# A change to a kernel

A Trainium2 kernel in raw Bass. Each change is traced through the code before it is run; then its result is given, and at the end why.

## The inputs

From the reference program:

~~~python
kernel_name = 'mk_lm_tower_d1_tok_ids512_r4_755688'
~~~

The reference program's inputs, by name, type and shape:

~~~text
x: int32 [32, 512]
L0_tok_pos_table: float32 [512, 128]
L0_tok_nest_table: float32 [16, 128]
L0_tok_seg_table: float32 [8, 128]
L0_tok_W: float32 [384, 128]
L0_attn_qkv_w: float32 [384, 128]
L0_attn_qkv_b: float32 [384]
L0_attn_out_w: float32 [128, 128]
L0_attn_out_b: float32 [128]
L0_ffn_gate_w: float32 [4, 128]
L0_ffn_thr_w: float32 [1, 128]
L0_ffn_fc1_w: float32 [4, 128, 128]
L0_ffn_lora_A: float32 [4, 128, 16]
L0_ffn_lora_B: float32 [4, 16, 128]
L0_ffn_fc2_w: float32 [4, 128, 128]
~~~

## The kernel

This version passes the check below. Parts that the changes do not touch are left out, as marked.

~~~python
from contextlib import ExitStack
import concourse.bass as bass
from concourse import mybir
ALU = mybir.AluOpType
ACT = mybir.ActivationFunctionType
AX = mybir.AxisListType
F32 = mybir.dt.float32
BF16 = mybir.dt.bfloat16
I32 = mybir.dt.int32
P = 128
NSEQ, S = 32, 512
NT = S // P
NH, HC = 8, 16
NE, NR = 4, 16
Q = 32
NNEST, NSEG = 16, 8
SEGROW = 64
HOT = 96
STK = 6 * HC
KROWS = STK + 3 * NH
SLOTS = 16
WREP = 1
TILES = NH * NT
MSTART = 8
RING, MIX = 3, 4
U = 4
HB, H2 = 5, 2
PE_ORDER = [("max", 0), ("scores", 0), ("product", 0), ("scores", 1), ("max", 1), ("values", 0)]
PRODUCTS = [
    ("project", -2), ("embed", 4), ("fc1_3", -3), ("low", -3), ("none", None), ("xn2T", -2), ("out", -3), ("gates", -2),
    ("turn_gates", -2), ("fc1_0", -2), ("fc1_1", -2), ("mT", 1), ("q", 4), ("fc1_2", -2), ("k", 4), ("v", 4),
]
BESIDE = (3, 7, 11)
ACT_WORK = [
    (1, 2, "qk", 3, 0), (2, 2, "relu", -3, 3), (3, 1, "qk", 3, 1), (4, 0, "ctx", -1, 1), (5, 2, "xn2T", -2, 0),
    (8, 0, "gates", -2, 0), (9, 0, "gate_exp", -2, 0), (9, 1, "relu", -2, 0), (10, 1, "relu", -2, 1),
    (12, 0, "rT", 4, 0), (12, 0, "mT", 1, 0), (12, 0, "ctx", 0, 0), (12, 1, "wT", -2, 0), (13, 1, "relu", -2, 2),
    (15, 2, "v", 4, 0),
]
DVE_WORK = [
    (0, 1, "add_attention", -2, 0), (1, 0, "stats2", -2, 0), (1, 1, "stats2", -2, 1), (2, 0, "moments2", -2, 0),
    (2, 1, "add_pos", 4, 0), (3, 0, "stats1", 4, 0), (3, 1, "stats1", 4, 1), (4, 0, "weigh", -3, 0),
    (5, 0, "moments1", 4, 0), (6, 1, "finish", -3, 0), (7, 1, "invert_den", -1, 0),
    (8, 1, "gate", -2, 0), (9, 1, "gate", -2, 1), (10, 0, "gate", -2, 2), (10, 0, "gate", -2, 3),
    (13, 0, "add_qk", 4, 0), (15, 0, "add_qk", 4, 1), (15, 2, "hot", 5, 0),
]
POOL_WORK = [
    ("scale", 3, 0), ("add_bias", 3, 0), ("scale", 3, 1), ("rstd2", -2, 0), ("norm2", -2, 0),
    ("second", 3, 0), ("residual", 3, 0), ("third", 3, 0), ("rstd1", 4, 0),
    ("second", 3, 1), ("residual", 3, 1), ("third", 3, 1), ("normalise", -1, 0), ("v", 3, 0),
]
SP_WORK = [
    ("piece", 3, (0, 0)), ("piece", 3, (1, 0)), ("den_out", -1, 1), ("piece", 3, (0, 1)), ("den_in", -1, 0),
    ("piece", 3, (0, 2)), ("ids", 5, 0), ("out", -3, 0), ("piece", 3, (1, 1)), ("rden_out", -1, 0), ("piece", 3, (1, 2)),
    ("rden_in", -1, 0), ("rstd_out", 4, 0), ("den_out", 0, 0), ("max_in", 1, 0), ("weights_out", -2, 0),
    ("rstd_in", 4, 0), ("weights_in", -2, 0), ("stack", 3, 0), ("stack", 3, 1),
]
SP_FILL = [
    ("ids", 5, 0), ("piece", 3, (0, 0)), ("piece", 3, (1, 0)), ("piece", 3, (0, 1)), ("piece", 3, (0, 2)),
    ("piece", 3, (1, 1)), ("rstd_out", 4, 0), ("rstd_in", 4, 0), ("piece", 3, (1, 2)), ("stack", 3, 0), ("stack", 3, 1),
    ("max_in", 1, 0),
]
POOL_FILL = [
    ("add_bias", 3, 0), ("scale", 3, 0), ("scale", 3, 1), ("rstd1", 4, 0),
    ("second", 3, 0), ("residual", 3, 0), ("third", 3, 0), ("second", 3, 1), ("residual", 3, 1), ("third", 3, 1), ("v", 3, 0),
]
EPS = 1e-5
QSCALE = HC ** -0.5
STACK = [(0, 0, 3), (3 * HC, 1, 2), (5 * HC, 2, 1)]
def tower(nc, x, posT, catT, consts, ident, tokW, qkvT, qkb, bv, ob, woT, wo_q, gateT, fc1T, loA, loBT, fc2T, out):
    ids_dram = nc.dram_tensor("ids_dram", (NSEQ, 2, S), BF16, kind="Internal").ap()
    stack_dram = nc.dram_tensor("stack_dram", (2, 2, HC, 3, NH, S), BF16, kind="Internal").ap()
    den_dram = nc.dram_tensor("den_dram", (NH, S), F32, kind="Internal").ap()
    rden_dram = nc.dram_tensor("rden_dram", (2, 4, 2, S), F32, kind="Internal").ap()
    rstd_dram = nc.dram_tensor("rstd_dram", (NT, P), F32, kind="Internal").ap()
    w_dram = nc.dram_tensor("w_dram", (NE, WREP, S), F32, kind="Internal").ap()
    with ExitStack() as ctx:
        def sb(name, shape, dt=F32):
            return ctx.enter_context(nc.sbuf_tensor(name, shape, dt))
        def sem(name):
            return ctx.enter_context(nc.semaphore(name))
        sc = ctx.enter_context(nc.psum_tensor("sc", [P, RING, S], F32))
        pv = ctx.enter_context(nc.psum_tensor("pv", [P, S], F32))
        mix = ctx.enter_context(nc.psum_tensor("mix", [P, MIX, S], F32))
        def aux(name, n=NT):
            bank = mix[:, (3 * [p for p, _ in PRODUCTS].index(name) + 1) % MIX]
            return bank if n == 1 else bank.rearrange("p (j n) -> p j n", j=n)
        def max_bank(m):
            return mix[:, (3 * ((MSTART + m // 2) % SLOTS) + 2 * (m % 2)) % MIX]
        probs = sb("probs", [P, 8, 2, S])
        posT_sb = probs[:, 6, 0, :]
        fc2T_sb = probs[:, 6, 1, :].rearrange("p (e n) -> p e n", e=NE)
        catT_sb = sb("catT_sb", [P, HOT])
        const_sb = sb("const_sb", [P, 4 + NH])
        id32 = sb("id32", [P, P])
        id16 = sb("id16", [P, P], BF16)
        tokW_sb = sb("tokW_sb", [P, 3, P])
        qkb_sb = sb("qkb_sb", [P, 2])
        qb_sb = sb("qb_sb", [P, 1])
        bv_sb = sb("bv_sb", [P, 1])
        ob_sb = sb("ob_sb", [1, P])
        ones_sb = sb("ones_sb", [1, P])
        woT_sb = sb("woT_sb", [P, P])
        wo_q_sb = sb("wo_q_sb", [P, P])
        gateT_sb = sb("gateT_sb", [P, Q])
        fc1T_sb = sb("fc1T_sb", [P, NE, P])
        loA_sb = sb("loA_sb", [P, NE, Q])
        loBT_sb = sb("loBT_sb", [P, NE, Q])
        exp_w = sb("exp_w", [P, P])
        posW = sb("posW", [P, NT, P])
        obias = sb("obias", [P, P])
        table = sb("table", [HOT, 4, P], BF16)
        posQK = sb("posQK", [P, 2, S])
        posV = sb("posV", [P, NT, P])
        minus_half = sb("minus_half", [P, NT])
        eps_sb = sb("eps_sb", [P, NT])
        after = sb("after", [P, 1])
        xf, opens, closes, zeros, delta, depth, lowest = (probs[0:NSEQ, i // 2, i % 2, :] for i in range(7))
        xi, segi = (probs[0:NSEQ, 4, i, :].bitcast(I32) for i in range(2))
        ids_sb = sb("ids_sb", [NSEQ, 2, S], BF16)
        tab = [probs[0:HOT, 5, 0, :], probs[0:HOT, 5, 1, :], probs[0:HOT, 7, 0, :], probs[0:HOT, 7, 1, :]]
        tab16 = probs[0:HOT, 3, 1, :].bitcast(BF16).rearrange("p (i n) -> p i n", i=2)
        ids_b = sb("ids_b", [HOT, S], BF16)
        onehot = sb("onehot", [HOT, S], BF16)
        h_sb = sb("h_sb", [P, NT, P])
        hb_sb = sb("hb_sb", [P, HB, NT, P])
        bn1 = sb("bn1", [P, NT, 6])
        mv1 = sb("mv1", [P, NT, 2])
        ve1 = sb("ve1", [P, NT])
        rstd1 = sb("rstd1", [P, 2, NT])
        rstdb = sb("rstdb", [P, S])
        v32 = sb("v32", [P, NT, NH, HC])
        qk32 = sb("qk32", [P, 2, S])
        qkr = sb("qkr", [P, 2, S])
        pieces = sb("pieces", [P, 2, 3, S], BF16)
        vals = sb("vals", [P, U, NT, NH, Q])
        qstk = sb("qstk", [P, U, NH, S], BF16)
        kstk = sb("kstk", [P, U, NH, S], BF16)
        negmax = sb("negmax", [P, NH, NT])
        mres = sb("mres", [P, NT, NH])
        mpc = sb("mpc", [P, NT, 3, NH], BF16)
        mT = sb("mT", [3 * NH, S], BF16)
        ctx_sb = sb("ctx_sb", [P, 2, 2, S])
        den = sb("den", [P, Q])
        rden = sb("rden", [P, Q])
        rdenb = sb("rdenb", [P, 2, S])
        ctxh = sb("ctxh", [P, 2, S])
        ctxn = sb("ctxn", [P, S])
        h2 = sb("h2", [P, H2, NT, P])
        bn2 = sb("bn2", [P, NT, 6])
        mv2 = sb("mv2", [P, NT, 2])
        ve2 = sb("ve2", [P, NT])
        rstd2 = sb("rstd2", [P, NT])
        xn2 = sb("xn2", [P, NT, P])
        xn2T = sb("xn2T", [P, S])
        gat = sb("gat", [P, P])
        lmax = sb("lmax", [P, NT])
        lsub = sb("lsub", [P, NT, 5])
        lexp = sb("lexp", [P, NT, 5])
        gden = sb("gden", [P, NT, 2])
        grec = sb("grec", [P, NT, 2])
        gsm = sb("gsm", [P, NT, NE])
        gad = sb("gad", [P, NT, NE])
        gsel = sb("gsel", [P, NT, NE])
        wsum = sb("wsum", [P, NT])
        wsafe = sb("wsafe", [P, NT])
        wrec = sb("wrec", [P, NT])
        wts = sb("wts", [P, 2 * NT, NE])
        turned = sb("turned", [Q + NT, P])
        wT, rT = turned[0:NT * NE, :], turned[Q:Q + NT, :]
        wrow = sb("wrow", [P, S])
        hid = sb("hid", [P, NE, S])
        low = sb("low", [P, S])
        centre = hid[:, 0, 384:512]
        qkvT_sb = hid[:, 0, 0:384].rearrange("p (i n) -> p i n", i=3)
        qkvC = hid[:, 1, 0:384].rearrange("p (i n) -> p i n", i=3)
        posWT = hid[:, 2, :]
        catWT = hid[:, 3, 0:HOT]
        out_sb = sb("out_sb", [P, NT, P])
        s_x = sem("s_x")
        s_emb_w = sem("s_emb_w")
        s_w = sem("s_w")
        s_heads = sem("s_heads")
        s_set = sem("s_set")
        s_setmm = sem("s_setmm")
        s_setcp = sem("s_setcp")
        s_idset = sem("s_idset")
        s_qb = sem("s_qb")
        s_table = sem("s_table")
        s_idsout = sem("s_idsout")
        s_const = sem("s_const")
        s_pconst = sem("s_pconst")
        s_ids = sem("s_ids")
        s_hot = sem("s_hot")
        s_embmm, s_h, s_hb = sem("s_embmm"), sem("s_h"), sem("s_hb")
        s_bn1, s_mv1, s_ve1, s_rstd1 = (sem(n) for n in ("s_bn1", "s_mv1", "s_ve1", "s_rstd1"))
        s_rstdout, s_rstdin = sem("s_rstdout"), sem("s_rstdin")
        s_rTmm, s_rT = sem("s_rTmm"), sem("s_rT")
        s_centre, s_foldmm, s_fold, s_fold2mm, s_pos = (sem(n) for n in ("s_centre", "s_foldmm", "s_fold", "s_fold2mm", "s_pos"))
        s_raw, s_scaled = sem("s_raw"), sem("s_scaled")
        s_v32, s_vpos = sem("s_v32"), sem("s_vpos")
        s_qmm, s_kmm, s_vmm = sem("s_qmm"), sem("s_kmm"), sem("s_vmm")
        s_qk32 = sem("s_qk32")
        s_v = sem("s_v")
        s_pc0, s_res0, s_pc1, s_pc2 = sem("s_pc0"), sem("s_res0"), sem("s_pc1"), sem("s_pc2")
        s_pcout = [sem(f"s_pcout{a}") for a in "qk"]
        s_stk = [sem(f"s_stk{a}") for a in "qk"]
        s_mxmm, s_max = sem("s_mxmm"), sem("s_max")
        s_mp = sem("s_mp")
        s_mTmm, s_mT, s_mrow = sem("s_mTmm"), sem("s_mT"), sem("s_mrow")
        s_score, s_exp, s_pv, s_ctx = sem("s_score"), sem("s_exp"), sem("s_pv"), sem("s_ctx")
        s_denout, s_denin, s_rden, s_rdout = sem("s_denout"), sem("s_denin"), sem("s_rden"), sem("s_rdout")
        s_rdin = [sem(f"s_rdin{g}") for g in range(2)]
        s_ctxh, s_ctxn = sem("s_ctxh"), sem("s_ctxn")
        s_zrow = sem("s_zrow")
        s_projmm, s_h2 = sem("s_projmm"), sem("s_h2")
        s_bn2, s_mv2, s_ve2, s_rstd2, s_xn2 = sem("s_bn2"), sem("s_mv2"), sem("s_ve2"), sem("s_rstd2"), sem("s_xn2")
        s_hc2 = sem("s_hc2")
        s_xn2Tmm, s_xn2T = sem("s_xn2Tmm"), sem("s_xn2T")
        s_gat, s_turnmm = sem("s_gat"), sem("s_turnmm")
        s_gatmm = sem("s_gatmm")
        s_gate = sem("s_gate")
        s_gexp = sem("s_gexp")
        s_wTmm, s_wT, s_wout, s_win = sem("s_wTmm"), sem("s_wT"), sem("s_wout"), sem("s_win")
        s_fc1mm, s_hid = sem("s_fc1mm"), sem("s_hid")
        s_lomm, s_low = sem("s_lomm"), sem("s_low")
        s_outmm, s_out, s_store = sem("s_outmm"), sem("s_out"), sem("s_store")
        def upto(eng, s, b, per=1, k=None):
            k = per if k is None else k
            if isinstance(b, int):
                value = min(per * b + k, per * NSEQ)
                if value > 0:
                    eng.wait_ge(s, value)
            else:
                eng.wait_ge(s, b * per + k)
        def ring_free(eng, s, b, i):
            upto(eng, s, b, TILES, i - RING + 1 if i >= RING else min(i - 1, 0))
        def runs(b):
            return not isinstance(b, int) or 0 <= b < NSEQ
        def steps(eng, step):
            for t in range(-5, NSEQ + 3):
                step(t, t % U)
        block = ctx.enter_context(nc.Block())
        @block.sync
        def _(sp):
            sp.dma_start(xi, x).then_inc(s_x, 16)
            for dst, src in [(posT_sb, posT), (tokW_sb[:], tokW), (catT_sb[:], catT), (const_sb[:], consts), (id32[:], ident)]:
                sp.dma_start(dst, src).then_inc(s_emb_w, 16)
            sp.wait_ge(s_idset, 2)
            sp.dma_start(ids_dram, ids_sb[:]).then_inc(s_idsout, 16)
            for g in range(2):
                sp.dma_start(rden_dram[g, :, 1 - g], zeros[0:4, :]).then_inc(s_zrow, 16)
            sp.wait_ge(s_idsout, 16)
            sp.wait_ge(s_zrow, 32)
            def load_ids(b):
                upto(sp, s_hot, b - 1)
                sp.dma_start(ids_b[0:SEGROW, :], ids_dram[b, 0].partition_broadcast(SEGROW)).then_inc(s_ids, 16)
                sp.dma_start(ids_b[SEGROW:HOT, :], ids_dram[b, 1].partition_broadcast(HOT - SEGROW)).then_inc(s_ids, 16)
            def store_piece(b, side, p):
                upto(sp, (s_pc0, s_pc1, s_pc2)[p], b, 2, side + 1)
                if p == 0:
                    upto(sp, s_stk[side], b - 2, 48)
                sp.dma_start(stack_dram[b % 2, side, :, p].rearrange("c h s -> h c s"),
                             pieces[:, side, p, :]).then_inc(s_pcout[side], 16)
            def load_qstack(b, u):
                upto(sp, s_pcout[0], b, 48)
                upto(sp, s_score, b - U, TILES)
                for row, p, n in STACK:
                    sp.dma_start(qstk[row:row + n * HC, u, :, :],
                                 stack_dram[b % 2, 0, :, p].unsqueeze(1).broadcast_to([HC, n, NH, S])).then_inc(s_stk[0], 16)
            def load_kstack(b, u):
                upto(sp, s_pcout[1], b, 48)
                upto(sp, s_score, b - U, TILES)
                for row, _, n in STACK:
                    sp.dma_start(kstk[row:row + n * HC, u, :, :], stack_dram[b % 2, 1, :, 0:n]).then_inc(s_stk[1], 16)
            def store_den(b, g, u):
                upto(sp, s_ctx, b, 2, g + 1)
                upto(sp, s_denin, b - 1, 16)
                row = (HC, 0)[g]
                sp.dma_start(den_dram[4 * g:4 * g + 4], ctx_sb[row:P:Q, u % 2, g, :]).then_inc(s_denout, 16)
            def store_weights(b):
                upto(sp, s_wT, b)
                upto(sp, s_win, b - 1, 16)
                for r in range(WREP):
                    sp.dma_start(w_dram[:, r].rearrange("e (j n) -> j e n", n=P), wT).then_inc(s_wout, 16)
            def load_max(b, u):
                upto(sp, s_mT, b)
                sp.dma_start(qstk[STK:KROWS, u, :, :],
                             mT[:].unsqueeze(1).broadcast_to([3 * NH, NH, S])).then_inc(s_mrow, 16)
            def load_den(b):
                upto(sp, s_denout, b, 32)
                upto(sp, s_rden, b - 1)
                sp.dma_start(den[:], den_dram.rearrange("h (k s) -> (h k) s", s=Q)).then_inc(s_denin, 16)
            def store_rden(b):
                for g in range(2):
                    upto(sp, s_rdin[g], b - 1, 16)
                upto(sp, s_rden, b)
                for g in range(2):
                    sp.dma_start(rden_dram[g, :, g].rearrange("q (k s) -> q k s", s=Q),
                                 rden[64 * g:64 * g + 64, :]).then_inc(s_rdout, 16)
            def load_rden(b):
                for g in range(2):
                    upto(sp, s_ctxh, b - 1, 2, g + 1)
                    if g == 0:
                        upto(sp, s_rdout, b, 32)
                    sp.dma_start(rdenb[:, g, :],
                                 rden_dram[g].rearrange("q a s -> (q a) s").unsqueeze(1).broadcast_to([8, HC, S])
                                 ).then_inc(s_rdin[g], 16)
            def store_rstd(b):
                upto(sp, s_rT, b)
                upto(sp, s_rstdin, b - 1, 16)
                sp.dma_start(rstd_dram, rT).then_inc(s_rstdout, 16)
            def load_rstd(b):
                upto(sp, s_scaled, b - 1, 2)
                upto(sp, s_rstdout, b, 16)
                sp.dma_start(rstdb[:], rstd_dram.rearrange("j p -> (j p)").partition_broadcast(P)).then_inc(s_rstdin, 16)
            def load_weights(b):
                upto(sp, s_low, b - 1)
                upto(sp, s_wout, b, 16 * WREP)
                sp.dma_start(wrow[:], w_dram.rearrange("e r s -> (e r) s").unsqueeze(1).broadcast_to([NE * WREP, Q // WREP, S])
                             ).then_inc(s_win, 16)
            def store_out(b):
                upto(sp, s_out, b)
                sp.dma_start(out[b].rearrange("(j p) d -> p j d", p=P), out_sb[:]).then_inc(s_store, 16)
            work = {
                "ids": lambda b, u, _: load_ids(b),
                "piece": lambda b, u, part: store_piece(b, *part),
                "stack": lambda b, u, side: (load_qstack, load_kstack)[side](b, u),
                "den_in": lambda b, u, _: load_den(b),
                "rden_out": lambda b, u, _: store_rden(b),
                "rden_in": lambda b, u, _: load_rden(b),
                "weights_in": lambda b, u, _: load_weights(b),
                "max_in": lambda b, u, _: load_max(b, u),
                "den_out": lambda b, u, g: store_den(b, g, u),
                "weights_out": lambda b, u, _: store_weights(b),
                "out": lambda b, u, _: store_out(b),
                "rstd_out": lambda b, u, _: store_rstd(b),
                "rstd_in": lambda b, u, _: load_rstd(b),
            }
            def step(t, u):
                for name, ahead, part in (SP_FILL if t < -1 else SP_WORK):
                    if runs(t + ahead):
                        work[name](t + ahead, (u + ahead) % U, part)
            nc.disable_value_cache = True
            steps(sp, step)
            nc.disable_value_cache = False
            sp.wait_ge(s_store, 16 * NSEQ)
        @block.gpsimd
        def _(pool):
            for v in range(U):
                pool.memset(vals[:, v, :, 0:4, HC:Q], 1.0).then_inc(s_pconst, 1)
                pool.memset(vals[:, v, :, 4:NH, 0:HC], 1.0).then_inc(s_pconst, 1)
            def rstd(b, mv, ve, rs, s_mv, s_ve, s_rs):
                upto(pool, s_mv, b, NT)
                pool.tensor_tensor(ve[:], mv[:, :, 1], eps_sb[:], ALU.add).then_inc(s_ve, 1)
                upto(pool, s_ve, b)
                pool.tensor_tensor(rs, ve[:], minus_half[:], ALU.pow).then_inc(s_rs, 1)
            def rstd_first(b):
                upto(pool, s_v, b - 2, 2)
                upto(pool, s_rTmm, b - 2)
                rstd(b, mv1, ve1, rstd1[:, b % 2], s_mv1, s_ve1, s_rstd1)
            def rstd_second(b):
                upto(pool, s_xn2, b - 1)
                rstd(b, mv2, ve2, rstd2[:], s_mv2, s_ve2, s_rstd2)
            def add_bias(b, u):
                upto(pool, s_h, b)
                upto(pool, s_h2, b - HB)
                pool.tensor_tensor(hb_sb[:, b % HB], h_sb[:], obias[:].unsqueeze(1).broadcast_to([P, NT, P]),
                                   ALU.add).then_inc(s_hb, 1)
            def residual(b, side):
                upto(pool, s_pc0, b, 2, side + 1)
                pool.tensor_tensor(qkr[:, side, :], qk32[:, side, :], pieces[:, side, 0, :],
                                   ALU.subtract).then_inc(s_res0, 1)
            def second(b, side):
                upto(pool, s_pc0, b, 2, side + 1)
                upto(pool, s_pcout[side], b - 1, 48)
                pool.tensor_tensor(pieces[:, side, 1, :], qk32[:, side, :], pieces[:, side, 0, :],
                                   ALU.subtract).then_inc(s_pc1, 1)
            def norm2(b, u):
                upto(pool, s_mv2, b, NT)
                upto(pool, s_xn2Tmm, b - 1)
                pool.tensor_tensor(xn2[:], h2[:, b % H2], mv2[:, :, 0:1].broadcast_to([P, NT, P]),
                                   ALU.subtract).then_inc(s_hc2, 1)
                upto(pool, s_rstd2, b)
                upto(pool, s_hc2, b)
                pool.tensor_tensor(xn2[:], xn2[:], rstd2[:].unsqueeze(2).broadcast_to([P, NT, P]),
                                   ALU.mult).then_inc(s_xn2, 1)
            def third(b, side):
                upto(pool, s_pc1, b, 2, side + 1)
                upto(pool, s_res0, b, 2, side + 1)
                upto(pool, s_pcout[side], b - 1, 48)
                pool.tensor_tensor(pieces[:, side, 2, :], qkr[:, side, :], pieces[:, side, 1, :],
                                   ALU.subtract).then_inc(s_pc2, 1)
            def scale(b, side):
                upto(pool, s_rstdin, b, 16)
                upto(pool, s_raw, b, 2, side + 1)
                pool.tensor_tensor(qk32[:, side, :], qk32[:, side, :], rstdb[:], ALU.mult).then_inc(s_scaled, 1)
            def value(b, u):
                upto(pool, s_v32, b)
                if b == 0:
                    pool.wait_ge(s_pos, 3)
                pool.tensor_tensor(v32[:], v32[:], posV[:].rearrange("p j (h c) -> p j h c", h=NH),
                                   ALU.add).then_inc(s_vpos, 1)
                upto(pool, s_vpos, b)
                upto(pool, s_rstd1, b)
                upto(pool, s_pv, b - U, 8)
                for g, col in ((0, 0), (1, HC)):
                    pool.tensor_tensor(vals[:, u, :, 4 * g:4 * g + 4, col:col + HC], v32[:, :, 4 * g:4 * g + 4],
                                       rstd1[:, b % 2].unsqueeze(2).unsqueeze(3).broadcast_to([P, NT, 4, HC]),
                                       ALU.mult).then_inc(s_v, 1)
            def normalise(b, u):
                for g in range(2):
                    upto(pool, s_rdin[g], b, 16)
                    pool.tensor_tensor(ctxh[:, g, :], ctx_sb[:, u % 2, g, :], rdenb[:, g, :],
                                       ALU.mult).then_inc(s_ctxh, 1)
                upto(pool, s_ctxh, b, 2)
                upto(pool, s_projmm, b - 1)
                pool.tensor_tensor(ctxn[:], ctxh[:, 0, :], ctxh[:, 1, :], ALU.add).then_inc(s_ctxn, 1)
            pool.wait_ge(s_setcp, 4)
            pool.wait_ge(s_const, 3)
            work = {
                "rstd1": lambda b, u, _: rstd_first(b),
                "rstd2": lambda b, u, _: rstd_second(b),
                "scale": lambda b, u, side: scale(b, side),
                "v": lambda b, u, _: value(b, u),
                "residual": lambda b, u, side: residual(b, side),
                "second": lambda b, u, side: second(b, side),
                "third": lambda b, u, side: third(b, side),
                "norm2": lambda b, u, _: norm2(b, u),
                "add_bias": lambda b, u, _: add_bias(b, u),
                "normalise": lambda b, u, _: normalise(b, u),
            }
            def step(t, u):
                for name, ahead, part in (POOL_FILL if t < -1 else POOL_WORK):
                    if runs(t + ahead):
                        work[name](t + ahead, (u + ahead) % U, part)
            steps(pool, step)
        @block.scalar
        def _(act):
            weights = [(qkvT_sb, qkvT), (loBT_sb[:], loBT), (fc2T_sb, fc2T), (bv_sb[:], bv), (ob_sb[:], ob), (woT_sb[:], woT),
                       (qkb_sb[:], qkb), (wo_q_sb[:], wo_q), (gateT_sb[:], gateT),
                       (fc1T_sb[:], fc1T), (loA_sb[:], loA)]
            for dst, src in weights:
                act.dma_start(dst, src).then_inc(s_w, 16)
            act.wait_ge(s_w, 16 * len(weights))
            act.mul(qb_sb[:], qkb_sb[:, 0:1], QSCALE).then_inc(s_qb, 1)
            act.wait_ge(s_qb, 1)
            act.wait_ge(s_foldmm, 1)
            act.copy(posWT, sc[:, 0]).then_inc(s_fold, 1)
            act.wait_ge(s_foldmm, 2)
            act.copy(catWT, sc[:, 1, 0:HOT]).then_inc(s_fold, 1)
            act.wait_ge(s_foldmm, 3)
            act.mul(qkvC[:, 0], sc[:, 2, 0:P], QSCALE).then_inc(s_fold, 1)
            act.copy(qkvC[:, 1:3], sc[:, 2, P:3 * P].rearrange("p (i n) -> p i n", i=2)).then_inc(s_fold, 1)
            for side in range(2):
                act.wait_ge(s_fold2mm, 2 + side)
                act.copy(posQK[:, side, :], sc[:, 1 + side]).then_inc(s_pos, 1)
            act.wait_ge(s_fold2mm, 4)
            act.copy(posV[:], pv[:].rearrange("p (j n) -> p j n", j=NT)).then_inc(s_pos, 1)
            def fill_heads():
                act.copy(kstk[STK:KROWS, 0, :, :],
                         const_sb[STK:KROWS, 4:4 + NH].unsqueeze(2).broadcast_to([3 * NH, NH, S])).then_inc(s_const, 1)
                act.wait_ge(s_const, 4)
                for u in range(1, U):
                    act.dma_start(kstk[STK:KROWS, u, :, :], kstk[STK:KROWS, 0, :, :]).then_inc(s_heads, 16)
            def exp(b, i):
                c = i // 2
                upto(act, s_score, b, TILES, i + 1)
                if i % 8 == 0:
                    upto(act, s_pv, b, 8, 2 * (c // 4) - 2)
                act.activation(probs[:, c % 8, i % 2], sc[:, i % RING], ACT.Exp).then_inc(s_exp, 1)
            def copy_qk(b, side):
                upto(act, s_scaled, b, 2, side + 1)
                act.activation(qk32[:, side, :], qk32[:, side, :], ACT.Identity,
                               bias=(qb_sb[:], qkb_sb[:, 1:2])[side]).then_inc(s_qk32, 1)
                upto(act, s_qk32, b, 2, side + 1)
                upto(act, s_pcout[side], b - 1, 48)
                act.copy(pieces[:, side, 0, :], qk32[:, side, :]).then_inc(s_pc0, 1)
            def copy_v(b):
                upto(act, s_vmm, b)
                upto(act, s_v, b - 1, 2)
                act.copy(v32[:], aux("v", 1).rearrange("p (j h c) -> p j h c", j=NT, h=NH)).then_inc(s_v32, 1)
            def copy_mT(b):
                upto(act, s_mTmm, b)
                upto(act, s_mrow, b - 1, 16)
                act.copy(mT[:], aux("mT", 1)[0:3 * NH]).then_inc(s_mT, 1)
            def copy_ctx(b, g, u):
                upto(act, s_pv, b, 8, 4 * g + 4)
                upto(act, s_ctxh, b - 2, 2, g + 1)
                upto(act, s_denout, b - 2, 32)
                act.copy(ctx_sb[:, u % 2, g, :], pv[:]).then_inc(s_ctx, 1)
            def copy_xn2T(b):
                upto(act, s_xn2Tmm, b)
                upto(act, s_fc1mm, b - 1, NE)
                act.copy(xn2T[:], aux("xn2T", 1)).then_inc(s_xn2T, 1)
            def copy_gates(b):
                upto(act, s_gatmm, b)
                upto(act, s_turnmm, b - 1)
                act.copy(gat[:], aux("gates", 1)[:, 0:P]).then_inc(s_gat, 1)
            def gate_exp(b):
                upto(act, s_gate, b, 13, 3)
                upto(act, s_gate, b - 1, 13, 7)
                act.activation(lexp[:], lsub[:], ACT.Exp).then_inc(s_gexp, 1)
            def copy_wT(b):
                upto(act, s_wTmm, b)
                upto(act, s_wout, b - 1, 16 * WREP)
                act.copy(wT, aux("mT", 1)[Q:Q + NT * NE, 0:P]).then_inc(s_wT, 1)
            def copy_rT(b):
                upto(act, s_rTmm, b)
                upto(act, s_rstdout, b - 1, 16)
                act.copy(rT, aux("mT", 1)[2 * Q:2 * Q + NT, 0:P]).then_inc(s_rT, 1)
            def relu(b, e):
                upto(act, s_fc1mm, b, NE, e + 1)
                upto(act, s_lomm, b - 1)
                act.activation(hid[:, e, :], aux(f"fc1_{e}", 1), ACT.Relu).then_inc(s_hid, 1)
# ... lines 516 to 527 left out
            def step(t, u):
                for c in range(SLOTS):
                    if t == -4 and c == 13:
                        fill_heads()
                    for place in range(3):
                        for name, ahead, part in [w[2:] for w in ACT_WORK if w[:2] == (c, place)]:
                            if runs(t + ahead):
                                work[name](t + ahead, (u + ahead) % U, part)
                        if place < 2 and runs(t):
                            exp(t, 2 * c + place)
            steps(act, step)
        @block.tensor
        def _(pe):
# ... lines 541 to 564 left out
            def fold_positions():
                pe.wait_ge(s_setcp, 4)
                for side in range(2):
                    pe.matmul(sc[:, 1 + side], qkvC[:, side], posWT, start=True, stop=True).then_inc(s_fold2mm, 1)
                for j in range(NT):
                    mm = pe.matmul(pv[:, j * P:(j + 1) * P], posWT[:, j * P:(j + 1) * P], qkvC[:, 2], start=True, stop=True)
                mm.then_inc(s_fold2mm, 1)
# ... lines 572 to 598 left out
            def scores(b, m, u):
                h, j = m // NT, m % NT
                if m == 0:
                    for side in range(2):
                        upto(pe, s_stk[side], b, 48)
                pe.matmul(max_bank(m), qstk[0:STK, u, h, j * P:(j + 1) * P],
                          kstk[0:STK, u, h, :], start=True, stop=True).then_inc(s_mxmm, 1)
            def embed(b):
                upto(pe, s_hot, b)
                for j in range(NT):
                    mm = pe.matmul(aux("embed")[:, j, :], onehot[:, j * P:(j + 1) * P], table[:, 0], start=True, stop=True)
                mm.then_inc(s_embmm, 1)
            def turn(b, name, src, ready, n_ready, signal):
                upto(pe, ready, b, n_ready)
                for j in range(NT):
                    mm = pe.transpose(aux(name)[:, j, :], src[:, j, :], id32[:])
                mm.then_inc(signal, 1)
            def qk(b, side):
                upto(pe, s_hot, b)
                if b == 0:
                    pe.wait_ge(s_table, 2)
                pe.matmul(aux("qk"[side], 1), table[:, 1 + side], onehot[:], start=True, stop=True).then_inc((s_qmm, s_kmm)[side], 1)
            def v(b):
                upto(pe, s_hot, b)
                for j in range(NT):
                    mm = pe.matmul(aux("v")[:, j, :], onehot[:, j * P:(j + 1) * P], table[:, 3], start=True, stop=True)
                mm.then_inc(s_vmm, 1)
            def turn_max(b):
                upto(pe, s_mp, b, 4)
                for j in range(NT):
                    mm = pe.matmul(aux("mT")[0:3 * NH, j, :], mpc[:, j].rearrange("p a h -> p (a h)"), id16[:],
                                   start=True, stop=True)
                mm.then_inc(s_mTmm, 1)
            def project(b):
                upto(pe, s_ctxn, b)
                for j in range(NT):
                    mm = pe.matmul(aux("project")[:, j, :], ctxn[:, j * P:(j + 1) * P], wo_q_sb[:], start=True, stop=True)
                mm.then_inc(s_projmm, 1)
            def gates(b):
                upto(pe, s_xn2T, b)
                for j in range(NT):
                    mm = pe.matmul(aux("gates", 1)[Q * j:Q * j + Q, 0:P], gateT_sb[:], xn2T[:, j * P:(j + 1) * P],
                                   start=True, stop=True)
                mm.then_inc(s_gatmm, 1)
            def turn_gates(b):
                upto(pe, s_gat, b)
                pe.transpose(aux("turn_gates", 1)[:, 0:P], gat[:], id32[:]).then_inc(s_turnmm, 1)
            def fc1(b, e):
                upto(pe, s_xn2T, b)
                pe.matmul(aux(f"fc1_{e}", 1), fc1T_sb[:, e, :], xn2T[:], start=True, stop=True).then_inc(s_fc1mm, 1)
            def low_rank(b):
                upto(pe, s_hid, b, NE)
                for e in range(NE):
                    mm = pe.matmul(aux("low", 1)[Q * e:Q * e + Q], loA_sb[:, e, :], hid[:, e, :], start=True, stop=True)
                mm.then_inc(s_lomm, 1)
            def turn_weights(b):
                upto(pe, s_gate, b, 13)
                pe.matmul(aux("mT", 1)[Q:2 * Q, 0:P], wts[:].rearrange("p j e -> p (j e)"), id32[:],
                          start=True, stop=True).then_inc(s_wTmm, 1)
            def turn_rstd(b):
                upto(pe, s_rstd1, b)
                pe.matmul(aux("mT", 1)[2 * Q:2 * Q + NT, 0:P], rstd1[:, b % 2], id32[:],
                          start=True, stop=True).then_inc(s_rTmm, 1)
            def experts_out(b):
                upto(pe, s_low, b)
                for j in range(NT):
                    mm = pe.matmul(aux("out")[:, j, :], low[:, j * P:(j + 1) * P], exp_w[:], start=True, stop=True)
                mm.then_inc(s_outmm, 1)
# ... lines 667 to 683 left out
            def mix_user(t, n):
                t, c, kind = t + n // (3 * SLOTS), n // 3 % SLOTS, n % 3
                if kind == 1:
                    name, ahead = PRODUCTS[c]
                    if name == "none":
                        return -1, (s_h, 1, 1)
                    if name == "mT" and runs(t - 2):
                        return t - 2, (s_wT, 1, 1)
                    if name == "mT" and not runs(t + 1):
                        return t + 4, (s_rT, 1, 1)
                    return t + ahead, products[name][1]
                return t + (2 if c >= MSTART else 1), (s_max, TILES, 2 * ((c - MSTART) % SLOTS) + kind // 2 + 1)
            def mix_free(t, n):
                for before in range(n - MIX, -6 * SLOTS, -MIX):
                    b, (read, per, k) = mix_user(t, before)
                    if runs(b):
                        upto(pe, read, b, per, k)
                        return
            def row_tile(t, u, c, i):
                ahead = 2 if c >= MSTART else 1
                if runs(t + ahead):
                    mix_free(t, 3 * c + 2 * i)
                    scores(t + ahead, 2 * ((c - MSTART) % SLOTS) + i, (u + ahead) % U)
# ... lines 707 to 747 left out
        def _(dve):
            n_set = [0]
            def link(ins):
                n_set[0] += 1
                ins.then_inc(s_set, 1)
                dve.wait_ge(s_set, n_set[0])
# ... lines 754 to 782 left out
            def cut_table(a, b):
                n = (b - a) * P
                full, second, third, first = (x[:, 0:n] for x in tab)
                low16, mid16 = tab16[:, 0, 0:n], tab16[:, 1, 0:n]
                link(dve.tensor_copy(low16, full))
                link(dve.tensor_tensor(second, full, low16, ALU.subtract))
                link(dve.tensor_copy(mid16, second))
                link(dve.tensor_tensor(third, second, mid16, ALU.subtract))
                link(dve.tensor_scalar(first, low16, const_sb[0:HOT, 1:2], None, ALU.mult))
                link(dve.scalar_tensor_tensor(full, mid16, const_sb[0:HOT, 2:3], first, ALU.mult, ALU.add))
                dve.scalar_tensor_tensor(table[:, a:b].rearrange("p i n -> p (i n)"), third, const_sb[0:HOT, 3:4], full,
                                         ALU.mult, ALU.add).then_inc(s_table, 1)
            def copy_weights():
                dve.wait_ge(s_setmm, 3)
                dve.tensor_copy(exp_w[:], mix[:, 2, 0:P]).then_inc(s_setcp, 1)
                dve.wait_ge(s_setmm, 4)
                dve.tensor_copy(obias[:], pv[:, 0:P]).then_inc(s_setcp, 1)
            def cut_folded():
                dve.wait_ge(s_table, 1)
                dve.wait_ge(s_fold2mm, 1)
                dve.tensor_copy(tab[0][:, 0:3 * P], sc[0:HOT, 0, 0:3 * P]).then_inc(s_setcp, 1)
                dve.wait_ge(s_setcp, 5)
                cut_table(1, 4)
            dve.wait_ge(s_setcp, 2)
            cut_table(0, 1)
            def hot(b):
                upto(dve, s_ids, b, 32)
                upto(dve, s_embmm, b - 1)
                upto(dve, s_vmm, b - 1)
                dve.tensor_scalar(onehot[:], ids_b[:], const_sb[0:HOT, 0:1], None, ALU.is_equal).then_inc(s_hot, 1)
            def add_pos(b):
                upto(dve, s_embmm, b)
                upto(dve, s_hb, b - 1)
                upto(dve, s_bn1, b - 1, NT)
                dve.tensor_tensor(h_sb[:], aux("embed"), posW[:], ALU.add).then_inc(s_h, 1)
            def add_qk(b, side):
                upto(dve, (s_qmm, s_kmm)[side], b)
                if b == 0:
                    dve.wait_ge(s_pos, 2)
                upto(dve, s_pc1, b - 1, 2, side + 1)
                upto(dve, s_res0, b - 1, 2, side + 1)
                dve.tensor_tensor(qk32[:, side, :], aux("qk"[side], 1), posQK[:, side, :], ALU.add).then_inc(s_raw, 1)
            def stats(b, src, bn, s_src, s_bn, half):
                upto(dve, s_src, b)
                for j in (2 * half, 2 * half + 1):
                    dve.bn_stats(bn[:, j, :], src[:, j, :]).then_inc(s_bn, 1)
            def moments(b, bn, mv, s_bn, s_mv):
                upto(dve, s_bn, b, NT)
                dve.memset(after[:], 0.0)
                for j in range(NT):
                    dve.bn_aggr(mv[:, j, :], bn[:, j, :]).then_inc(s_mv, 1)
            def row_max(b, m):
                upto(dve, s_mxmm, b, 32, m + 1)
                dve.tensor_reduce(negmax[:, m // NT, m % NT:m % NT + 1], max_bank(m), AX.X, ALU.max,
                                  negate=True).then_inc(s_max, 1)
            def cut_max(b):
                nm = negmax[:].rearrange("p h j -> p j h")
                upto(dve, s_max, b, 32)
                upto(dve, s_mTmm, b - 1)
                dve.tensor_copy(mpc[:, :, 0, :], nm).then_inc(s_mp, 1)
                upto(dve, s_mp, b, 4, 1)
                dve.tensor_tensor(mres[:], nm, mpc[:, :, 0, :], ALU.subtract).then_inc(s_mp, 1)
                upto(dve, s_mp, b, 4, 2)
                dve.tensor_copy(mpc[:, :, 1, :], mres[:]).then_inc(s_mp, 1)
                upto(dve, s_mp, b, 4, 3)
                dve.tensor_tensor(mpc[:, :, 2, :], mres[:], mpc[:, :, 1, :], ALU.subtract).then_inc(s_mp, 1)
            def invert_den(b):
                upto(dve, s_denin, b, 16)
                upto(dve, s_rdout, b - 1, 16)
                dve.reciprocal(rden[:], den[:]).then_inc(s_rden, 1)
            def add_attention(b, u):
                upto(dve, s_projmm, b)
                upto(dve, s_hb, b)
                upto(dve, s_hc2, b - H2)
                dve.tensor_tensor(h2[:, b % H2], aux("project"), hb_sb[:, b % HB], ALU.add).then_inc(s_h2, 1)
            def gate_first(b):
                upto(dve, s_turnmm, b)
                logit = aux("turn_gates", 1)[:, 0:P].rearrange("p (j q) -> p j q", q=Q)
                dve.tensor_reduce(lmax[:], logit[:, :, 0:NE], AX.X, ALU.max).then_inc(s_gate, 1)
                dve.tensor_scalar(lsub[:, :, NE:NE + 1], logit[:, :, NE:NE + 1], -1.0, 87.0,
                                  ALU.mult, ALU.min).then_inc(s_gate, 1)
                upto(dve, s_gate, b, 13, 1)
                dve.tensor_tensor(lsub[:, :, 0:NE], logit[:, :, 0:NE], lmax[:].unsqueeze(2).broadcast_to([P, NT, NE]),
                                  ALU.subtract).then_inc(s_gate, 1)
            def gate_second(b):
                upto(dve, s_gexp, b)
                dve.tensor_reduce(gden[:, :, 0:1], lexp[:, :, 0:NE], AX.X, ALU.add).then_inc(s_gate, 1)
                dve.tensor_scalar(gden[:, :, 1:2], lexp[:, :, NE:NE + 1], 1.0, None, ALU.add).then_inc(s_gate, 1)
                upto(dve, s_gate, b, 13, 5)
                dve.reciprocal(grec[:], gden[:]).then_inc(s_gate, 1)
                upto(dve, s_gate, b, 13, 6)
                dve.tensor_tensor(gsm[:], lexp[:, :, 0:NE], grec[:, :, 0:1].broadcast_to([P, NT, NE]),
                                  ALU.mult).then_inc(s_gate, 1)
                upto(dve, s_gate, b, 13, 7)
                dve.scalar_tensor_tensor(gad[:], grec[:, :, 1:2].broadcast_to([P, NT, NE]), -1.0 / NE, gsm[:],
                                         ALU.mult, ALU.add).then_inc(s_gate, 1)
            def gate_third(b):
                upto(dve, s_gate, b, 13, 8)
                dve.tensor_scalar(gsel[:], gad[:], 0.0, None, ALU.max).then_inc(s_gate, 1)
                upto(dve, s_gate, b, 13, 9)
                dve.tensor_reduce(wsum[:], gsel[:], AX.X, ALU.add).then_inc(s_gate, 1)
            def gate_fourth(b):
                upto(dve, s_gate, b, 13, 10)
                dve.scalar_tensor_tensor(wsafe[:], wsum[:], 0.0, wsum[:], ALU.is_equal, ALU.add).then_inc(s_gate, 1)
                upto(dve, s_gate, b, 13, 11)
                dve.reciprocal(wrec[:], wsafe[:]).then_inc(s_gate, 1)
                upto(dve, s_gate, b, 13, 12)
                upto(dve, s_wTmm, b - 1)
                dve.tensor_tensor(wts[:, 0:NT], gsel[:], wrec[:].unsqueeze(2).broadcast_to([P, NT, NE]),
                                  ALU.mult).then_inc(s_gate, 1)
            def weigh(b):
                upto(dve, s_lomm, b)
                upto(dve, s_win, b, 16)
                upto(dve, s_outmm, b - 1)
                dve.tensor_tensor(low[:], aux("low", 1), wrow[:], ALU.mult).then_inc(s_low, 1)
            def finish(b, u):
                upto(dve, s_outmm, b)
                upto(dve, s_store, b - 1, 16)
                dve.tensor_tensor(out_sb[:], aux("out"), h2[:, b % H2], ALU.add).then_inc(s_out, 1)
            def tile_max(t, c, i):
                ahead = 2 if c >= MSTART else 1
                if runs(t + ahead):
                    row_max(t + ahead, 2 * ((c - MSTART) % SLOTS) + i)
# ... lines 906 to 934 left out
_INS = ["x", "posT", "catT", "consts", "ident", "tokW", "qkvT", "qkb", "bv", "ob", "woT", "wo_q", "gateT", "fc1T",
        "loA", "loBT", "fc2T"]
def kernel(**inputs):
# ... lines 938 to 976 left out
    args = [nc.dram_tensor(f"in_{k}", arrays[f"in_{k}"].shape, mybir.dt.from_np(arrays[f"in_{k}"].dtype),
                           kind="ExternalInput").ap() for k in _INS]
    args.append(nc.dram_tensor("out", (NSEQ, S, P), F32, kind="ExternalOutput").ap())
# ... lines 980 to 983 left out
~~~

## The check

Each version is built for the chip and then run in the instruction-level simulator with its race detector on. The run must end, and the outputs must be finite and agree with the reference within bounds. A version can fail by a data race, a semaphore race, a deadlock, NaN or inf, wrong values, a read of memory that it has not written, or a refusal by the build. The simulator fills memory that was never written with NaN and refuses most reads of bytes that still belong to an earlier tile.

## Change 1, to the kernel above

~~~diff
--- before.py
+++ after.py
@@ -52,8 +52,8 @@
 SP_WORK = [
     ("piece", 3, (0, 0)), ("piece", 3, (1, 0)), ("den_out", -1, 1), ("piece", 3, (0, 1)), ("den_in", -1, 0),
     ("piece", 3, (0, 2)), ("ids", 5, 0), ("out", -3, 0), ("piece", 3, (1, 1)), ("rden_out", -1, 0), ("piece", 3, (1, 2)),
-    ("rden_in", -1, 0), ("rstd_out", 4, 0), ("den_out", 0, 0), ("max_in", 1, 0), ("weights_out", -2, 0),
-    ("rstd_in", 4, 0), ("weights_in", -2, 0), ("stack", 3, 0), ("stack", 3, 1),
+    ("rden_in", -1, 0), ("stack", 3, 0), ("stack", 3, 1), ("rstd_out", 4, 0), ("den_out", 0, 0), ("max_in", 1, 0), ("weights_out", -2, 0),
+    ("rstd_in", 4, 0), ("weights_in", -2, 0),
 ]
 SP_FILL = [
     ("ids", 5, 0), ("piece", 3, (0, 0)), ("piece", 3, (1, 0)), ("piece", 3, (0, 1)), ("piece", 3, (0, 2)),
~~~

### Trace

1. The diff is one hunk in `SP_WORK`. `("stack", 3, 0), ("stack", 3, 1)` move from the end of the list to just after `("rden_in", -1, 0)`. They now precede `rstd_out`, `den_out` (0, 0), `max_in`, `weights_out`, `rstd_in` and `weights_in`. Touched: `qstk`/`kstk` rows 0..95 of slot (t+3)%4, reads of `stack_dram`, and increments of `s_stk[0]`, `s_stk[1]`. `SP_FILL` (t < -1) keeps its order.

2. Could the earlier place deadlock? The stack waits for `upto(sp, s_pcout[0], b, 48)` with b = t+3, and likewise for side 1. All six `piece` entries stand before the new place, so those DMAs are issued already. It also waits for `upto(sp, s_score, b - U, TILES)`, which is block t-1. The pieces of t+3 come after `copy_qk` at ACT c=1 and c=3 of step t. ACT issues those after all exps of step t-1, and these waited on every score of t-1. The wait needs nothing from the entries that now follow, so no cycle appears.

3. Are the buffers free? Slot (t+3)%4 was last used by block t-1, and 32 scores of t-1 are awaited. The shift scores of t-1 ran two steps before. `load_max` writes rows 96..119, while the stacks write 0..95. `stack_dram` has two halves, and a new piece 0 waits for `s_stk` of b-2. The overwrite side closes on `s_score`.

4. Can the increments on `s_stk` be mistaken for another block's? One semaphore per side serves all blocks: 3 DMAs times 16 give 48 per block. The consumer is PE: `upto(pe, s_stk[side], b, 48)` when m == 0. `row_tile` gives m = 0 at c = MSTART = 8, ahead 2. So in step t PE waits at c=8 for block t+2, value 48(t+2)+48. Block t+2 was loaded in SP step t-1; block t+3 is loaded in step t. The wait is exact only if the loads of t+3 are issued after PE passes c=8 of step t, or after block t+2 is otherwise known to have landed.

5. Old order: `rstd_out` waited for `s_rT` of t+4 and `max_in` for `s_mT` of t+1. ACT makes both at c=12, from PE results of product slot 11 (`mT` is PRODUCTS[11]). With `turn_max` in that slot, PE had already met its c=8 wait. Hence every load of t+3 came after the wait for t+2. In the fill, `rstd_out` precedes the stacks in the same way.

6. New order, first trip that uses it, t = -1: the stack loads block 2 and PE at c=8 waits for block 1, value 96. Before the stack SP meets: pieces of block 2, whose `s_stk` wait is for b-2 = 0, value 48; `ids` of block 4, which needs `s_hot` of 3; and its own `s_pcout`. `den_out`, `den_in`, `out`, `rden_out` and `rden_in` have negative blocks and do not run. The pieces go back to Pool `third`, ACT c=3 and, through the Pool queue's `rstd1`, DVE `moments1` at c=5. None of these reaches PE c=8, and none waits for block 1's stack.

7. So three DMAs of block 1 and three of block 2 may be in flight on `s_stk[0]` together. Block 1 could stand at 48+32 with its last DMA partial, and early engine increments of block 2 could bring the count to 96. The Trainium skill's DMA page states that two DMAs in flight sharing a semaphore let a wait pass before the earlier one has landed, and that DMAs on one queue do not complete in order. Being issued first by SP therefore does not close it.

8. Middle trip, t = 10: the stack loads 13 and PE waits at c=8 for block 12, value 624. SP has additionally met `rden_out` (DVE c=7, place 1) and `out` (DVE c=6). These are still before c=8, and the row maxima at c=7 belong to block 11. Nothing in these waits places the loads of 13 after PE's c=8 wait. Last trip: block 31 loads at t = 28 while PE awaits block 30.

9. PE `step` and `product` are partly left out, but the printed `row_tile` places the wait and no printed SP wait covers it. Should the wait pass early, `max_bank(m)` matmuls would read rows still being written, a data race that follows from the early pass. The root is the count: increments of block b+1 are not ordered with the wait for block b, at t = -1. No deadlock and no overwrite was found. The forecast is a semaphore race on `s_stk`.

Verdict before the run: it fails with a semaphore race (chance of passing: 8 in 100).

### Result

The version failed with a semaphore race.

~~~text
SemaphoreRace: SP (I-149) increments semaphore 146:s_stkq from 96 to 112 and is not ordered after PE (I-7863)'s wait for it >= 96, which can be met by SP (I-124) (incremented it to 64), SP (I-125) (incremented it to 80), SP (I-126) (incremented it to 96) and also by SP (I-125) (incremented it to 80), SP (I-126) (incremented it to 96) and this update: on hardware the wait may pass after either.
~~~

## Trying a fix

Step 7 found it. PE's I-7863 waits for block 1 at 96; I-124, I-125 and I-126 are block 1's loads, and I-149, 96 to 112, is block 2's first on `s_stkq`. Side 1 has the same slip, so both loaders must await the preceding block's count.

~~~diff
--- before.py
+++ after.py
@@ -264,4 +264,5 @@
                              pieces[:, side, p, :]).then_inc(s_pcout[side], 16)
             def load_qstack(b, u):
+                upto(sp, s_stk[0], b - 1, 48)
                 upto(sp, s_pcout[0], b, 48)
                 upto(sp, s_score, b - U, TILES)
@@ -270,4 +271,5 @@
                                  stack_dram[b % 2, 0, :, p].unsqueeze(1).broadcast_to([HC, n, NH, S])).then_inc(s_stk[0], 16)
             def load_kstack(b, u):
+                upto(sp, s_stk[1], b - 1, 48)
                 upto(sp, s_pcout[1], b, 48)
                 upto(sp, s_score, b - U, TILES)
~~~

SP now waits for 48b before it issues block b's three loads on a side, so these increments follow every increment that PE's wait for block b - 1 counted. Block 0 gets no wait, because the value is 0. The awaited loads were issued one step earlier and need nothing later, so no deadlock arises. The early place in `SP_WORK` stays. Buffer waits are unchanged; an ordering that rested on the old place in left-out code is the remaining risk. Chance of passing: 93 in 100.

The patched version passed the check.

The pass confirms that the named race is gone and shows no other fault; the patched version was not run on a chip. The waits cure it and keep the new place. They give up any overlap of block b's loads with unfinished ones of block b - 1 on the same side. Neither hunk was tested alone. The cause's "must await" is too strong: loads ordered after PE's wait for block b - 1 would also be safe.

## Why change 1 failed

For a wait for at least a count, an increment that it did not count is safe if it comes after the wait or after the counted increments. Before the change, `rstd_out` and `max_in` likely supplied the first order; PE's `step` is left out. At the new place block 2's loads had neither order. A chip could be harmed: the Trainium skill's DMA page reports stale reads from this pattern in one trn2 test program.

The trace in hindsight. The forecast was right, and steps 4, 6 and 7 decided it: the wait at 96, block 2's loads issued in the same step, and no earlier SP wait reaching PE's c = 8.

Step 3 is false in "ran two steps before": the max scores of block t-1 run in step t-3 (c = 8 to 15) and step t-2 (c = 0 to 7). Its closing stands for `qstk` and `kstk`; its `stack_dram` part leans on the `s_stk` wait. In the patched version block b - 1 has landed before block b is issued.

Step 5's PE order rests on left-out lines. The data race in step 9 was not shown by a run.

To carry over. When a DMA load that shares one counting semaphore across blocks is moved earlier on its queue, check whether the waits it now precedes were what kept it behind the consumer's wait for the previous block. If they were, the load needs another order, either after that wait or after the increments that the wait counts, or the blocks in flight together need one semaphore each.
